# A change to a kernel

A Trainium2 kernel in raw Bass. Each change is traced through the code before it is run; then its result is given, and at the end why.

## The inputs

The reference program's inputs, by name, type and shape:

~~~text
L0_attn_a_x: float32 [16, 256, 128]
L0_attn_a_A_log: float32 [4, 64]
L0_attn_a_Dp: float32 [4, 128]
L0_attn_a_W_in: float32 [4, 512, 128]
L0_attn_a_b_in: float32 [4, 512]
L0_attn_a_W_xp: float32 [4, 64, 256]
L0_attn_a_b_xp: float32 [4, 64]
L0_attn_a_W_dt: float32 [4, 128, 256]
L0_attn_a_b_dt: float32 [4, 128]
L0_attn_a_W_out: float32 [4, 128, 256]
L0_attn_a_b_out: float32 [4, 128]
L0_attn_a_W_qkv: float32 [4, 384, 128]
L0_attn_a_b_qkv: float32 [4, 384]
L0_attn_a_W_ao: float32 [4, 128, 128]
L0_attn_a_b_ao: float32 [4, 128]
L0_attn_a_g1: float32 [4, 128]
L0_attn_a_be1: float32 [4, 128]
L0_attn_a_g2: float32 [4, 128]
L0_attn_a_be2: float32 [4, 128]
L0_attn_a_W_f1: float32 [4, 512, 128]
L0_attn_a_b_f1: float32 [4, 512]
L0_attn_a_W_f2: float32 [4, 128, 512]
L0_attn_a_b_f2: float32 [4, 128]
L0_attn_b_Wq: float32 [128, 128]
L0_attn_b_bq: float32 [128]
L0_attn_b_Wk: float32 [128, 128]
L0_attn_b_bk: float32 [128]
L0_attn_b_Wv: float32 [128, 128]
L0_attn_b_bv: float32 [128]
L0_attn_b_Wo: float32 [128, 128]
L0_attn_b_bo: float32 [128]
L0_attn_b_sample_idx: int32 [35]
L0_ffn_router_w: float32 [128, 16]
L0_ffn_expert_bias: float32 [16]
L0_ffn_shared_w1: float32 [1, 128, 512]
L0_ffn_shared_w2: float32 [1, 128, 512]
L0_ffn_shared_w3: float32 [1, 512, 128]
L0_ffn_routed_w1: float32 [16, 128, 128]
L0_ffn_routed_w2: float32 [16, 128, 128]
L0_ffn_routed_w3: float32 [16, 128, 128]
~~~

## The kernel

This version passes the check below. Parts that the changes do not touch are left out, as marked.

~~~python
from contextlib import ExitStack
import concourse.bass as bass
from concourse import mybir
F32 = mybir.dt.float32
F32R = mybir.dt.float32r
I32 = mybir.dt.int32
ALU = mybir.AluOpType
ACT = mybir.ActivationFunctionType
AX = mybir.AxisListType
ds = bass.ds
P = 128
BATCH, SEQ, D = 16, 256, 128
TOK = BATCH * SEQ
CH = 512
NC = TOK // CH
LAYERS, STATES, HEADS, DH = 4, 64, 16, 8
# ... lines 17 to 34 left out
ROWS = 112
PICKS = TOP * HEADS
TILES = PICKS // ROWS
# ... lines 38 to 46 left out
for _name, _n in (("wq", D), ("wk", D), ("wv", D), ("wo", 2 * D), ("bvb", D), ("bq", 1), ("bk", 1), ("bo", 1),
# ... lines 48 to 54 left out
def build_program(nc, x_d, mw_d, xp_d, tw_d, w12_d, gw_d, idx_d, out_d):
    ctx = ExitStack()
    with ctx:
# ... lines 58 to 94 left out
        def T(name, k=0, n=None):
            a, m = TW[name]
            return tw[:, a + k:a + k + (m if n is None else n)]
# ... lines 98 to 171 left out
        before = at("before", [P, ntile], where=w)
# ... lines 173 to 200 left out
        sqh = at("sqh", [P, 2, P], F32R, where=w)
        sql = at("sql", [P, 2, P], F32R, where=w)
        skt = at("skt", [P, 2, SEQ], where=w)
        svx = at("svx", [P, 3, 2, D + 2], where=w)
        soh = at("soh", [P, 2, PICKS], F32R, where=w)
        soht = at("soht", [ROWS, 2, TILES, SEQ], F32R, where=w)
        sqbd = at("sqbd", [P, PICKS], where=w)
        spr = at("spr", [ROWS, TILES, SEQ], where=w)
        spt = at("spt", [P, 2 * TILES, ROWS], where=w)
        sobd = at("sobd", [ROWS, TILES, D], where=w)
        sobh = at("sobh", [ROWS, TILES, D], F32R, where=w)
        sobl = at("sobl", [ROWS, TILES, D], F32R, where=w)
        sctx = at("sctx", [P, SEQ], where=w)
        srr = at("srr", [ROWS, BATCH, SEQ], where=w)
        sxc = at("sxc", [P, 2, SEQ], where=w)
        rank_t = at("rank_t", [P, 2, 2, P], where=w)
        headrep = at("headrep", [P, ROWS // HEADS, HEADS], where=w)
        headrow = at("headrow", [ROWS, D], where=w)
        step16 = at("step16", [ROWS, ROWS // HEADS - 1], where=w)
        first7 = at("first7", [ROWS, TILES], where=w)
        row16 = at("row16", [ROWS, 1], where=w)
        rowrank = at("rowrank", [ROWS, TILES], where=w)
        steps35 = at("steps35", [P, TOP], where=w)
        smx = at("smx", [ROWS, TILES], where=w)
        snm = at("snm", [ROWS, TILES], where=w)
        srec = at("srec", [ROWS, TILES], where=w)
# ... lines 227 to 239 left out
        hmx = at("hmx", [P, 4, 2, HEADS], where=w)
        hrow = at("hrow", [P, 2, 2, SEQ], where=w)
        hhl = at("hhl", [P, 2, 2, HEADS], F32R, where=w)
# ... lines 243 to 252 left out
        headmask = at("headmask", [P, HEADS], where=w)
        kbd = at("kbd", [P, 2, HEADS, SC], where=w)
        qf = at("qf", [P, 2, SEQ], where=w)
        mxq = at("mxq", [P, 2, 2, HEADS], where=w)
        mall = at("mall", [P, 2, BATCH, HEADS], where=w)
# ... lines 258 to 264 left out
        ps = ctx.enter_context(nc.psum_tensor("ps", [P, 8, CH], F32))
# ... lines 266 to 268 left out
        rank_d = nc.dram_tensor("rank_scratch", (BATCH * HEADS, SEQ), F32, kind="Internal").ap()
        counted = {}
        def counter(name, n=1):
            s = sem(name)
            counted[s.name] = (s, n)
            return s
# ... lines 275 to 295 left out
        dve_step = sem("dve_step")
# ... lines 297 to 323 left out
        m2_exp = counter("m2_exp")
        m2_log = counter("m2_log")
        m2_pos = counter("m2_pos")
        m2_delta = counter("m2_delta")
        m2_uin = counter("m2_uin")
        m2_adisc = counter("m2_adisc")
        m2_scan = counter("m2_scan")
        m3_sum = counter("m3_sum")
        m3_y = counter("m3_y")
        m3_out = counter("m3_out")
        m3_skip = counter("m3_skip")
        m3_res = counter("m3_res")
        f_h = counter("f_h", 4)
        f_g = counter("f_g", 4)
        f_low = counter("f_low", 2)
        f_acc = counter("f_acc", 2)
        f_out = counter("f_out")
        add_res = counter("add_res")
        e_h = counter("e_h")
        e_g = counter("e_g")
        e_s = counter("e_s")
        e_m = counter("e_m")
        e_w = counter("e_w")
        e_hi = counter("e_hi")
        e_lo = counter("e_lo")
        e_xh = counter("e_xh")
        e_xl = counter("e_xl")
        e_ev = counter("e_ev")
        e_t = counter("e_t")
        e_out = counter("e_out")
        slots_in = [counter(f"slots_in{k}", 16) for k in range(2)]
        rows_out = [sem(f"rows_out{k}") for k in range(4)]
        hd_xs = counter("hd_xs")
        hd_qk = counter("hd_qk")
        hd_q = counter("hd_q", 2)
        hd_hi = counter("hd_hi")
        hd_parts = counter("hd_parts")
        hd_spill = counter("hd_spill", 16)
        hd_scat = counter("hd_scat", 64)
        hd_am = counter("hd_am", 16)
        hd_max = [counter(f"hd_max{k}", 8 - 4 * k) for k in range(2)]
        hd_red = counter("hd_red", 4)
        hd_mhi = counter("hd_mhi")
        hd_mlo = counter("hd_mlo")
        hd_tp = counter("hd_tp")
        hd_mt = counter("hd_mt")
        hd_mx = counter("hd_mx", 32)
        hd_sc = counter("hd_sc", 8)
        hd_exp = counter("hd_exp", 8)
        hd_vp = counter("hd_vp")
        hd_v = counter("hd_v")
        hd_pv = counter("hd_pv", 4)
        hd_raw = counter("hd_raw")
        hd_sel = counter("hd_sel")
        hd_ln = counter("hd_ln")
        hd_rec = counter("hd_rec")
        hd_on = counter("hd_on")
        hd_aop = counter("hd_aop")
        hd_ao = counter("hd_ao")
        hd_bp = counter("hd_bp")
        hd_bo = counter("hd_bo")
        b_kbd = counter("b_kbd")
        sb_qk = counter("sb_qk")
        sb_v = counter("sb_v")
        sb_ga = counter("sb_ga")
        sb_sc = counter("sb_sc", 3)
        sb_pt = counter("sb_pt", 3)
        sb_o = counter("sb_o")
        sb_cx = counter("sb_cx")
        sb_out = counter("sb_out")
        sb_k = counter("sb_k")
        sb_vx = counter("sb_vx")
        sb_exp = counter("sb_exp", TILES)
        sb_ptc = counter("sb_ptc", 3)
        sb_ctx = counter("sb_ctx")
        sb_ql = counter("sb_ql")
        sb_oh = counter("sb_oh")
        sb_qbd = counter("sb_qbd")
        sb_nm = counter("sb_nm")
        sb_oht = counter("sb_oht")
        sb_obd = counter("sb_obd")
        sb_obh = counter("sb_obh")
        sb_obl = counter("sb_obl")
        sb_xc = counter("sb_xc")
        sb_rank = sem("sb_rank")
        sb_mean = sem("sb_mean")
        rows_in = [sem(f"rows_in{k}") for k in range(2)]
        b_q = counter("b_q")
        b_qf = counter("b_qf")
        b_s = counter("b_s", 2)
        b_mx = counter("b_mx", 2)
        b_m = counter("b_m", 2)
        def nth(s, c, k=0):
            n = counted[s.name][1]
            return n * c + (n * CREDIT + k + 1)
        def every(s, c):
            n = counted[s.name][1]
            return n * c + n * (CREDIT + 1)
        SETUP, LN0, SPLIT, STAGE_A, LN_B, EXP_F2 = range(6)
        def passed(eng, n):
            eng.wait_ge(phase_done, 4 * n + 4)
        def gate(eng, n):
            eng.drain().then_inc(phase_done, 1)
# ... lines 427 to 432 stand in the diff
            return l * 2 + 4
        def in_block(n, c, k):
            return n * (SHARED * NC + BATCHES) + (c * SHARED + k)
        def in_batch(n, g):
            return g + (n * (SHARED * NC + BATCHES) + SHARED * NC)
        def in_chunk(n, c):
            return c + n * (NC + BATCHES)
        def in_batch_x(n, g):
            return g + (n * (NC + BATCHES) + NC)
        def shared_out(n, c):
            return c + n * 2 * NC
        def routed_out(n, c):
            return c + (n * 2 * NC + NC)
        def turned(n, at, slots=False, back=False):
            return at + (n * (2 * NC + BATCHES) + (NC if slots else NC + BATCHES if back else 0))
        def joined(n, c):
            return c + (n * NC + NC)
        def evicted(n, at):
            return at + n * (NC + BATCHES)
        def products(s, size, h):
            o = ps[:, 2 * s:2 * s + 2, :].rearrange("p a (b h n) -> p a b h n", b=2, h=2)
            return o[:, :, :, h, :] if size == 4 else o[:, 0, :, h, :] if size == 2 else o[:, 0, 0, h, :]
        def packed(t, size):
            o = t[:, 0:size * P]
            return (o.rearrange("p (a b n) -> p a b n", a=2, b=2) if size == 4 else
                    o.rearrange("p (b n) -> p b n", b=2) if size == 2 else o)
        def piece_of(g):
            return next(j for j, end in enumerate(PIECE_ENDS) if FIRSTS[g] + SIZES[g] <= end)
        def piece_landed(n, j):
            return every(slots_in[j % 2], n * (len(PIECES) // 2) + j // 2)
        def rows_sent(n, k, g):
            return 16 * (n * sum(SIZES[k::4]) + (sum(SIZES[k:g + 1:4]) if g >= 0 else 0))
        def routed_step(n, event):
            return 4 * n + 1 + ["chosen", "first_set", "rest_set", "owners_set"].index(event)
        def heads(eng, step, last):
            step(0, 0, first=True, second=True)
            step(1, 1, second=True)
            with eng.Fori(0, 2) as i:
                for k in range(4):
                    step(i * 4 + (2 + k), (2 + k) % 4)
            step(10, 2)
            step(11, 3)
            step(12, 0)
            step(13, 1, n3=False)
            step(14, 2, n2=False, n3=False)
            step(15, 3, n1=False, n2=False, n3=False)
            last()
        pe_steps = {0: 1, 1: 6, "samples": 3, "rows": 4}
        act_steps = {0: 3, 1: 4}
        block = ctx.enter_context(nc.Block())
        @block.sync
        def _(sp):
            for c in range(NC):
                sp.dma_start(res[:, c * CH:(c + 1) * CH], x_d[:, c * CH:(c + 1) * CH]).then_inc(chunk_in[c], 16)
            for s, n in counted.values():
                sp.sem_inc(s, CREDIT * n)
            def load_layer(l):
                sp.dma_start(mw[:, 0:MSPLIT], mw_d[ds(l, 1), :, 0:MSPLIT].rearrange("o p n -> (o p) n"))\
                  .then_inc(load_m, 16)
                for hb in range(2):
                    sp.dma_start(wxp[:, hb, :, hb * STATES:(hb + 1) * STATES],
                                 xp_d[ds(l, 1)].rearrange("o p k n -> (o p) k n")).then_inc(load_m, 16)
            def load_network(l):
                sp.dma_start(mw[:, MSPLIT:MCOLS], mw_d[ds(l, 1), :, MSPLIT:MCOLS].rearrange("o p n -> (o p) n"))\
                  .then_inc(load_f, 16)
            def load_attention(l):
                sp.dma_start(tw[:], tw_d[ds(l, 1)].rearrange("o p n -> (o p) n")).then_inc(load_t, 16)
            sp.dma_start(idx_i[:], idx_d).then_inc(load_i, 16)
            sp.dma_start(w12raw[:], w12_d).then_inc(load_g, 16)
            sp.wait_ge(setup_done, 1)
            load_layer(0)
            load_attention(0)
            load_network(0)
            sp.dma_start(gw[:], gw_d).then_inc(load_g, 16)
            def head_attention(l):
# ... lines 508 to 576 left out
            for b in range(BATCH):
                if b >= 2:
                    sp.wait_ge(rows_in[b % 2], 16 * (b // 2))
                sp.dma_start(srr[:, b, :], rank_d[b * HEADS:(b + 1) * HEADS, :].unsqueeze(0)
                             .broadcast_to([ROWS // HEADS, HEADS, SEQ])).then_inc(rows_in[b % 2], 16)
# ... lines 582 to 589 left out
        def _(pe):
# ... lines 591 to 726 left out
            def head_attention(l, part="middle"):
                def project_qk(b, bank=7):
                    mm(ps[:, bank, 0:SEQ], T("wq"), xa[:, ds(b * SEQ, SEQ)], start=True, stop=True)
                    mm(ps[:, bank, SEQ:CH], T("wk"), xa[:, ds(b * SEQ, SEQ)], start=True, stop=True).then_inc(hd_qk, 1)
                def project_v(b):
                    pe.wait_ge(hd_xs, nth(hd_xs, l * BATCH + b))
                    for t in range(2):
                        last = mm(ps[:, 7, t * P:(t + 1) * P], hxs[:, t * P:(t + 1) * P], T("wv"),
                                  start=True, stop=True)
                    last.then_inc(hd_vp, 1)
                def row(o, r, qt, bank=0):
                    j, g = ORDER[o] // 4, ORDER[o] % 4
                    return mm(ps[:, bank + o % 2, qt * SEQ:(qt + 1) * SEQ],
                              hqk[r][32 * g:32 * g + 24, j, 0, qt * P:(qt + 1) * P],
# ... lines 741 to 745 left out
                def first_rows(pair):
                    b, o = pair // 8, 2 * pair % HEADS
# ... lines 748 to 751 left out
                def score(s, r, kt):
                    j, g = s // 4, s % 4
                    return mm(ps[:, 2 + g, kt * SEQ:(kt + 1) * SEQ],
                              hqk[r][32 * g:32 * g + 26, j, 1, kt * P:(kt + 1) * P],
                              hqk[r][32 * g:32 * g + 26, j, 0, :], start=True, stop=True)
                def values(b, j, r):
# ... lines 758 to 762 left out
                    for kt in range(2):
                        for g in range(GROUPS):
                            last = mm(ps[32 * g:32 * g + 32, 6, (j // 2) * SEQ:(j // 2 + 1) * SEQ],
                                      hvx[r][:, kt, g, j, :], hpt[:, j, g, kt, :],
                                      start=j % 2 + kt == 0, stop=j % 2 + kt == 2)
                    last.then_inc(hd_pv, 1)
                def maxima(b):
                    pe.wait_ge(hd_mlo, nth(hd_mlo, l * BATCH + b))
                    for qt in range(2):
                        last = nc.tensor.transpose(ps[0:32, 7, qt * P:(qt + 1) * P],
                                                   hhl[:, qt].bitcast(F32).rearrange("p x h -> p (x h)"), ident[:])
# ... lines 774 to 778 left out
                def out(b):
                    pe.wait_ge(hd_on, nth(hd_on, l * BATCH + b))
                    for x in range(2):
                        last = mm(ps[:, 7, 0:SEQ], T("wo", x * D, D), hon[:, x, :], start=x == 0, stop=x == 1)
                    last.then_inc(hd_aop, 1)
                def value_bias():
                    for x in range(2):
                        last = mm(ps[:, 7, 0:1], T("wo", x * D, D), T("bv", x, 1), start=x == 0, stop=x == 1)
# ... lines 787 to 898 left out
            def tokens(n):
                for c in range(NC):
                    bank = (0, 1, 2, 3, 7)[c % 5]
                    pe.wait_ge(e_ev, nth(e_ev, evicted(n, max(c - 5, -1))))
                    for t in range(4):
                        last = nc.tensor.transpose(ps[:, bank, t * P:(t + 1) * P],
# ... lines 905 to 912 left out
            def shared(n):
                pe.wait_ge(w3_set, 2 * n + 2)
                pe.wait_ge(e_ev, nth(e_ev, evicted(n, NC - 1)))
                def up(c, u, k):
# ... lines 917 to 923 left out
                    for bank, wh, wl, done in ((0, w1h, w1l, e_h), (2, w2h, w2l, e_g)):
                        o = ps[:, bank + s, :]
# ... lines 926 to 992 left out
                pe.wait_ge(e_out, nth(e_out, shared_out(n, NC - 1)))
                turn(0)
                own = {0: up(0)}
                turn(1)
                for g in range(BATCHES):
                    flip(g)
                    if g + 1 < BATCHES:
                        own[g + 1] = up(g + 1)
                    if g + 2 < BATCHES:
                        turn(g + 2)
                    down(g, *own[g])
            def collect(n, c):
                if c > 1:
                    pe.wait_ge(e_out, nth(e_out, routed_out(n, c - 2)))
                pe.wait_ge(add_res, nth(add_res, joined(n, c)))
                for t in range(4):
                    last = nc.tensor.transpose(ps[:, 6 + c % 2, t * P:(t + 1) * P], yback[:, c, 0, t, :], ident[:])
                last.then_inc(e_t, 1)
            def collected(c):
                if c == 0:
                    collect(0, 0)
                if c < NC - 1:
                    collect(0, c + 1)
                pe.wait_ge(e_out, nth(e_out, routed_out(0, c)))
            def experts(n):
                tokens(n)
                prefix(n)
                shared(n)
                routed(n)
                if n:
                    for c in range(NC):
                        collect(n, c)
            def choose():
                pe.wait_ge(gathered, 1)
                for g in range(2):
                    last = mm(ps[:, g, 0:8 * SC], T("wk"), xg[:, 8 * g:8 * g + 8, :], start=True, stop=True)
                last.then_inc(pe_step, 1)
                pe.wait_ge(sampled, 2)
                def project(b, u):
                    pe.wait_ge(b_qf, nth(b_qf, b - 2))
                    mm(ps[:, u, 0:SEQ], T("wq"), streams[:, ds(b * SEQ, SEQ)], start=True, stop=True).then_inc(b_q, 1)
                def sequence(b, u):
                    pe.wait_ge(b_qf, nth(b_qf, b))
                    pe.wait_ge(b_kbd, nth(b_kbd, b))
                    for qt in range(2):
                        pe.wait_ge(b_m, nth(b_m, b - 1, qt))
                        for g in range(2):
                            last = mm(ps[:, 2 + 2 * qt + g, 0:8 * SC], qf[:, u, qt * P:(qt + 1) * P],
                                      kbd[:, u, 8 * g:8 * g + 8, :], start=True, stop=True)
                        last.then_inc(b_s, 1)
                def rows(g):
                    pe.wait_ge(b_m, every(b_m, 8 * g + 7))
                    for qt in range(2):
                        last = nc.tensor.transpose(ps[:, 6, (2 * g + qt) * P:(2 * g + qt + 1) * P],
                                                   mall[:, qt, 8 * g:8 * g + 8, :], ident[:])
                    last.then_inc(pe_step, 1)
                project(0, 0)
                project(1, 1)
                with pe.Fori(0, BATCH // 4) as i:
                    for u in range(2):
                        sequence(i * 2 + u, u)
                        project(i * 2 + (u + 2), u)
                for b in range(BATCH // 2, BATCH):
                    sequence(b, b % 2)
                    if b + 2 < BATCH:
                        project(b + 2, b % 2)
                    if b == BATCH // 2:
                        rows(0)
                rows(1)
                pe.wait_ge(pool_step, cleared(LAYERS - 1) + 6)
                nc.tensor.transpose(ps[0:ROWS, 3, 0:P], headrep[:].rearrange("p r h -> p (r h)"), ident[:])\
                  .then_inc(sb_rank, 1)
                pe.wait_ge(sb_mean, 1)
                mm(ps[:, 4, 0:BATCH], T("wv"), xsum[:], start=True, stop=True).then_inc(sb_rank, 1)
            def sparse():
                def project_qk(b):
                    pe.wait_ge(sb_ql, nth(sb_ql, b - 1))
                    pe.wait_ge(sb_k, nth(sb_k, b - 1))
                    for qt in range(2):
                        at0 = b * SEQ + qt * P
                        mm(ps[:, 0, qt * P:(qt + 1) * P], xa[:, at0:at0 + P], T("wq"), start=True, stop=True)
                    mm(ps[:, 0, SEQ:CH], T("wk"), xa[:, b * SEQ:(b + 1) * SEQ], start=True, stop=True).then_inc(sb_qk, 1)
                def project_v(b):
                    pe.wait_ge(sb_xc, nth(sb_xc, b))
                    pe.wait_ge(sb_vx, nth(sb_vx, b - 1))
                    pe.wait_ge(sb_ctx, nth(sb_ctx, b - 3))
                    for kt in range(2):
                        last = mm(ps[:, 1, kt * P:(kt + 1) * P], sxc[:, b % 2, kt * P:(kt + 1) * P], T("wv"), start=True,
                                  stop=True)
                    last.then_inc(sb_v, 1)
                def gather(b):
# ... lines 1084 to 1098 stand in the diff
                                  skt[:, b % 2, :], start=True, stop=True)
                        if t in (1, 3, 4):
                            last.then_inc(sb_sc, 1)
                def turn(b):
                    s = score_bank(b)
                    for x in range(3):
                        pe.wait_ge(sb_exp, nth(sb_exp, b, min(2 * x + 1, TILES - 1)))
                        for j in range(4 * x, min(4 * x + 4, 2 * TILES)):
                            t, kt = j // 2, j % 2
                            last = nc.tensor.transpose(ps[:, s + x, (j % 4) * ROWS:(j % 4 + 1) * ROWS],
                                                       spr[:, t, kt * P:(kt + 1) * P], ident[0:ROWS, 0:ROWS])
                        last.then_inc(sb_pt, 1)
                def values(b):
                    s = score_bank(b)
# ... lines 1113 to 1120 stand in the diff
                    pe.wait_ge(sb_obl, nth(sb_obl, b))
                    pe.wait_ge(sb_oht, nth(sb_oht, b))
                    pe.wait_ge(hd_ao, nth(hd_ao, LAYERS * BATCH + b - 1))
                    if b == 0:
                        pe.wait_ge(sb_vx, nth(sb_vx, 2))
                    for t in range(TILES):
                        mm(ps[:, bank, 0:SEQ], sobh[:, t, :], soht[:, b % 2, t, :], start=t == 0, stop=False)
                        last = mm(ps[:, bank, 0:SEQ], sobl[:, t, :], soht[:, b % 2, t, :], start=False,
                                  stop=t == TILES - 1)
                    last.then_inc(sb_cx, 1)
                def out(b, bank=1, at0=0):
                    pe.wait_ge(sb_ctx, nth(sb_ctx, b))
                    if b + 3 < BATCH:
                        pe.wait_ge(sb_vx, nth(sb_vx, b + 3))
                    mm(ps[:, bank, at0:at0 + SEQ], T("wo", 0, D), sctx[:], start=True, stop=True).then_inc(sb_out, 1)
                project_qk(0)
                project_v(0)
                pe.wait_ge(mask_ready, 1)
                for g in range(2):
                    for qt in range(2):
                        last = nc.tensor.transpose(ps[:, 2, (2 * g + qt) * P:(2 * g + qt + 1) * P],
                                                   mwork[:, g, qt * P:(qt + 1) * P], ident[:])
                last.then_inc(sb_rank, 1)
                for b in range(BATCH + 1):
                    if b < BATCH:
                        gather(b)
                    if b >= 1:
                        turn(b - 1)
                    if b + 1 < BATCH:
                        project_qk(b + 1)
                    if b >= 2:
                        context(b - 2)
                    if b < BATCH:
                        scores(b)
                    if b + 1 < BATCH:
                        project_v(b + 1)
                    if b >= 1:
                        values(b - 1)
                    if b >= 2:
                        out(b - 2)
                return lambda: context(BATCH - 1, 7), lambda: out(BATCH - 1, 7, SEQ)
            gate(pe, SETUP)
            norm(0, res, ready=lambda c: pe.wait_ge(chunk_in[c], 16), hooks={"apart": None})
            gate(pe, LN0)
            gate(pe, SPLIT)
            with pe.Fori(0, LAYERS) as l:
                pe.wait_ge(load_m, l * 48 + 48)
                pe.sem_inc(waited, 1)
                m1(l)
                m2(l)
                m3(l)
                pe.wait_ge(load_t, l * 16 + 16)
                begin = head_attention(l, "begin")
                norm(l * 2 + 1, xa, ready=lambda c: pe.wait_ge(m3_res, nth(m3_res, l * NC + c)),
                     hooks={(0, 2): begin[0], (1, 0): begin[1], (1, 2): begin[2]})
                pe.wait_ge(ln_unit, every(ln_unit, l * (2 * NC) + (2 * NC - 1)))
                head_attention(l)
                end = head_attention(l, "end")
                norm(l * 2 + 2, xa, ready=lambda c: pe.wait_ge(hd_ao, nth(hd_ao, l * BATCH + c * 2 + 1)),
                     hooks={(0, 0): end[0], (0, 1): end[1]})
                pe.wait_ge(load_f, l * 16 + 16)
                pe.sem_inc(waited, 1)
                f(l)
            gate(pe, STAGE_A)
            pe.wait_ge(load_g, 32)
            norm(9, res, ready=lambda c: pe.wait_ge(add_res, nth(add_res, c)), hooks=routers(9))
            router(9, NC - 2)()
            router(9, NC - 1)()
            experts(0)
            norm(10, res, ready=collected, hooks={"apart": None})
            gate(pe, LN_B)
            pe.wait_ge(load_t, (LAYERS + 1) * 16)
            choose()
            last = sparse()
            norm(11, res, ready=lambda c: pe.wait_ge(hd_ao, nth(hd_ao, LAYERS * BATCH + (c * 2 + 1 if c != 1 else BATCH - 2))),
# ... lines 1196 to 1201 left out
        def _(act):
# ... lines 1203 to 1288 left out
            def head_attention(l, part="middle"):
                def evac_qk(b, bank=7):
# ... lines 1291 to 1293 left out
                    for a, bias in enumerate(("bq", "bk")):
                        A(hqk32[:, a, :], ps[:, bank, a * SEQ:(a + 1) * SEQ], ACT.Identity, bias=T(bias)).then_inc(hd_q, 1)
# ... lines 1296 to 1359 left out
                A(hbo[:], ps[:, 7, 0:1], ACT.Identity, bias=T("bo")).then_inc(hd_bo, 1)
# ... lines 1361 to 1365 left out
            def experts(n):
                act.wait_ge(pe_step, pe_steps[n])
                A(sg[:].rearrange("p t e -> p (t e)"), ps[:, 6, :], ACT.Sigmoid).then_inc(act_step, 1)
                for c in range(NC):
                    bank = (0, 1, 2, 3, 7)[c % 5]
                    act.wait_ge(e_t, nth(e_t, turned(n, c)))
                    rows = ps[:, bank, :].rearrange("p (t d) -> p t d", t=4)
# ... lines 1373 to 1423 left out
            def sparse():
                def evacuate(b):
                    act.wait_ge(sb_qk, nth(sb_qk, b))
                    act.wait_ge(sb_ga, nth(sb_ga, b - 1))
                    A(sqh[:].rearrange("p t n -> p (t n)"), ps[:, 0, 0:SEQ], ACT.Copy)
                    act.wait_ge(sb_sc, nth(sb_sc, b - 2, 2))
                    A(skt[:, b % 2, :], ps[:, 0, SEQ:CH], ACT.Identity, bias=T("bk")).then_inc(sb_k, 1)
# ... lines 1431 to 1434 left out
                def exps(b):
# ... lines 1436 to 1438 left out
                    for t in range(TILES):
                        A(spr[:, t, :], ps[0:ROWS, s + t // 2, (t % 2) * SEQ:(t % 2 + 1) * SEQ], ACT.Exp,
                          bias=snm[:, t:t + 1], scale=QSCALE).then_inc(sb_exp, 1)
                def turned_out(b):
                    s = score_bank(b)
                    act.wait_ge(sb_o, nth(sb_o, b - 1))
                    for x, n in enumerate((4, 4, 2)):
                        act.wait_ge(sb_pt, nth(sb_pt, b, x))
                        A(spt[:, 4 * x:4 * x + n, :].rearrange("p j n -> p (j n)"), ps[:, s + x, 0:n * ROWS], ACT.Copy)\
                            .then_inc(sb_ptc, 1)
                def high(b):
                    act.wait_ge(sb_obd, nth(sb_obd, b))
                    act.wait_ge(sb_cx, nth(sb_cx, b - 1))
                    A(sobh[:], sobd[:], ACT.Copy).then_inc(sb_obh, 1)
                def context(b, bank=1):
                    act.wait_ge(sb_cx, nth(sb_cx, b))
                    act.wait_ge(sb_out, nth(sb_out, b - 1))
                    A(sctx[:], ps[:, bank, 0:SEQ], ACT.Identity, bias=vmean[:, b:b + 1]).then_inc(sb_ctx, 1)
# ... lines 1457 to 1504 left out
            for g in range(2):
                A(ksg[:, 8 * g:8 * g + 8, :], ps[:, g, 0:8 * SC].rearrange("p (b s) -> p b s", s=SC), ACT.Identity,
                  bias=T("bk")).then_inc(sampled, 1)
            with act.Fori(0, BATCH // 2) as i:
                for u in range(2):
# ... lines 1510 to 1512 left out
                    A(qf[:, u, :], ps[:, u, 0:SEQ], ACT.Identity, bias=T("bq")).then_inc(b_qf, 1)
            act.wait_ge(sb_rank, 2)
            A(vmean[:], ps[:, 4, 0:BATCH], ACT.Identity, bias=T("bv", 0, 1), scale=1.0 / SEQ)
# ... lines 1516 to 1519 left out
        def _(dve):
# ... lines 1521 to 1654 left out
            def head_attention(l, part="middle"):
# ... lines 1656 to 1661 left out
                def two_maxima(b, o, r, bank=0):
# ... lines 1663 to 1665 left out
                    V.tensor_reduce(hmx[:, r].rearrange("p t (g j) -> p g t j", j=4)[:, g:g + 2, :, j],
                                    ps[:, bank:bank + 2, :].rearrange("p x (t k) -> p x t k", t=2), AX.X, ALU.max)\
# ... lines 1668 to 1673 left out
                def evac_qk(b):
# ... lines 1675 to 1677 left out
                    V.tensor_tensor(hqk32[:], ps[:, 7, :].rearrange("p (a n) -> p a n", a=2),
                                    T("bq", 0, 2).unsqueeze(2).broadcast_to([P, 2, SEQ]), ALU.add).then_inc(hd_q, 2)
# ... lines 1680 to 1709 left out
                for pair in range(12):
                    two_maxima(pair // 8, 2 * pair % HEADS, pair // 8, 2 * (pair % 3))
# ... lines 1712 to 1854 left out
            def choose():
# ... lines 1856 to 1858 left out
                V.tensor_scalar(xmean[:], xsum[:], 1.0 / SEQ, None, ALU.mult).then_inc(sb_mean, 1)
                dve.wait_ge(pool_step, cleared(LAYERS - 1) + 2)
                link(V.tensor_reduce(row16[:], step16[:], AX.X, ALU.add))
                link(V.tensor_tensor(rowrank[:], first7[:], row16[:].broadcast_to([ROWS, TILES]), ALU.add))
                dve.wait_ge(column_taken, SAMPLES)
                link(V.tensor_reduce(mxq[:, 0, 0, :].rearrange("p (b o) -> p b o", o=1), xg[:, :, 0:SAMPLES], AX.X,
                                     ALU.add))
                V.tensor_scalar(xg[:, :, SAMPLES], mxq[:, 0, 0, :], 1.0 / SAMPLES, None, ALU.mult)\
                    .then_inc(gathered, 1)
                def sequence(b, u):
                    for qt in range(2):
                        s = ps[:, 2 + 2 * qt:4 + 2 * qt, 0:8 * SC].rearrange("p g (h s) -> p g h s", s=SC)
                        dve.wait_ge(b_s, nth(b_s, b, qt))
                        dve.wait_ge(b_m, nth(b_m, b - 1, qt))
                        V.tensor_reduce(mxq[:, u, qt, :].rearrange("p (g h) -> p g h", g=2), s[:, :, :, 0:SAMPLES],
                                        AX.X, ALU.max).then_inc(b_mx, 1)
                        dve.wait_ge(b_mx, nth(b_mx, b, qt))
                        V.tensor_tensor(mall[:, qt, ds(b, 1), :].rearrange("p o (g h) -> p (o g) h", g=2),
                                        mxq[:, u, qt, :].rearrange("p (g h) -> p g h", g=2),
                                        s[:, :, :, SAMPLES], ALU.subtract).then_inc(b_m, 1)
                def rows(g):
                    dve.wait_ge(pe_step, pe_steps["rows"] + g)
                    V.tensor_copy(mwork[:, g, :], ps[:, 6, g * SEQ:(g + 1) * SEQ])
                    link(V.tensor_copy(mrow[:, g, :], ps[:, 6, g * SEQ:(g + 1) * SEQ]))
                def eight(g, rnd):
                    link(V.max(mtop[:, g, :], mwork[:, g, :]))
                    if 8 * rnd + 8 < TOP:
                        link(V.match_replace(mwork[:, g, :], mtop[:, g, :], mwork[:, g, :], -3.0e38))
                def needed(g):
                    least = mtop[:, g, (TOP - 1) % 8:(TOP - 1) % 8 + 1]
                    V.tensor_scalar(mgt[:, g, :], mrow[:, g, :], least, None, ALU.is_gt)
                    link(V.tensor_scalar(meq[:, g, :], mrow[:, g, :], least, None, ALU.is_equal))
                    V.tensor_reduce(mneed[:, g:g + 1], mgt[:, g, :], AX.X, ALU.add)
                    link(V.tensor_tensor_scan(mcum[:, g, :], meq[:, g, :], meq[:, g, :], 0.0, ALU.add, ALU.max))
                    link(V.tensor_scalar(mneed[:, g:g + 1], mneed[:, g:g + 1], -1.0, float(TOP), ALU.mult, ALU.add))
                def ranked(g):
                    link(V.scalar_tensor_tensor(mcum[:, g, :], mcum[:, g, :], mneed[:, g:g + 1], meq[:, g, :],
                                                ALU.is_le, ALU.mult))
                    link(V.tensor_tensor(mwork[:, g, :], mgt[:, g, :], mcum[:, g, :], ALU.add))
                    link(V.tensor_tensor_scan(mcum[:, g, :], mwork[:, g, :], mwork[:, g, :], 0.0, ALU.add, ALU.max))
                    return V.tensor_tensor(mwork[:, g, :], mwork[:, g, :], mcum[:, g, :], ALU.mult)
                rounds = (TOP + 7) // 8
                with dve.Fori(0, BATCH // 4) as i:
                    for u in range(2):
                        sequence(i * 2 + u, u)
                for b in range(BATCH // 2, BATCH):
                    sequence(b, b % 2)
                    step = b - BATCH // 2
                    if step == 0:
                        rows(0)
                    if step < rounds:
                        eight(0, step)
                    if step == rounds:
                        needed(0)
                    if step == rounds + 1:
                        ranked(0)
                rows(1)
                for rnd in range(rounds):
                    eight(1, rnd)
                needed(1)
                ranked(1).then_inc(mask_ready, 1)
                dve.wait_ge(sb_rank, 2)
                V.tensor_copy(headrow[:], ps[0:ROWS, 3, 0:P])
            def sparse():
                def low(b):
                    dve.wait_ge(sb_k, nth(sb_k, b))
                    V.tensor_tensor(sql[:].rearrange("p t n -> p (t n)"), ps[:, 0, 0:SEQ],
                                    sqh[:].rearrange("p t n -> p (t n)").bitcast(F32), ALU.subtract).then_inc(sb_ql, 1)
                def pick(b):
                    dve.wait_ge(sb_ga, nth(sb_ga, b - 1))
                    rank = rank_t[:, b // 8, :, (b % 8) * HEADS:(b % 8 + 1) * HEADS]
                    V.tensor_tensor(soh[:].rearrange("p t (r h) -> p t r h", h=HEADS),
                                    rank.unsqueeze(2).broadcast_to([P, 2, TOP, HEADS]),
                                    steps35[:].unsqueeze(1).unsqueeze(3).broadcast_to([P, 2, TOP, HEADS]),
                                    ALU.is_equal).then_inc(sb_oh, 1)
                def queries(b):
# ... lines 1935 to 1944 stand in the diff
                    dve.wait_ge(rows_in[b % 2], 16 * (b // 2 + 1))
                    dve.wait_ge(sb_cx, nth(sb_cx, b - 2))
                    V.tensor_tensor(soht[:, b % 2], srr[:, b, :].unsqueeze(1).broadcast_to([ROWS, TILES, SEQ]),
                                    rowrank[:].unsqueeze(2).broadcast_to([ROWS, TILES, SEQ]), ALU.is_equal)\
                        .then_inc(sb_oht, 1)
                def maxima(b):
                    s = score_bank(b)
                    for x, n in enumerate((2, 2, 1)):
                        dve.wait_ge(sb_sc, nth(sb_sc, b, x))
                        last = V.tensor_reduce(smx[:, 2 * x:2 * x + n],
                                               ps[0:ROWS, s + x, 0:n * SEQ].rearrange("p (t k) -> p t k", k=SEQ), AX.X,
                                               ALU.max)
                    link(last)
                    V.tensor_scalar(snm[:], smx[:], -QSCALE, None, ALU.mult).then_inc(sb_nm, 1)
                def divided(b):
# ... lines 1960 to 1966 stand in the diff
                                                      ALU.mult)
                    last.then_inc(sb_obd, 1)
                def low_part(b):
                    dve.wait_ge(sb_obh, nth(sb_obh, b))
                    V.tensor_tensor(sobl[:], sobd[:], sobh[:].bitcast(F32), ALU.subtract).then_inc(sb_obl, 1)
                def add(b, bank=1, at0=0):
                    dve.wait_ge(sb_out, nth(sb_out, b))
                    V.scalar_tensor_tensor(res[:, b * SEQ:(b + 1) * SEQ], ps[:, bank, at0:at0 + SEQ], T("bo"),
                                           res[:, b * SEQ:(b + 1) * SEQ], ALU.add, ALU.add).then_inc(hd_ao, 1)
                low(0)
                dve.wait_ge(sb_rank, 3)
                link(V.tensor_copy(rank_t[:].rearrange("p g t n -> p (g t n)"), ps[:, 2, :]))
                pick(0)
                for b in range(BATCH + 1):
                    if b < BATCH:
                        queries(b)
                    if b + 1 < BATCH:
                        pick(b + 1)
                    if b >= 1:
                        places(b - 1)
                    if b + 1 < BATCH:
                        low(b + 1)
                    if b < BATCH:
                        maxima(b)
                    if b >= 1:
                        divided(b - 1)
                    if b >= 2:
                        add(b - 2)
                    if b >= 1:
                        low_part(b - 1)
                return lambda: add(BATCH - 1, 7, SEQ)
            V.memset(acol[:, 3:4], EPS)
            V.memset(acol[:, 4:5], 0.0)
            gate(dve, SETUP)
            norm(0, xa)
            gate(dve, LN0)
            indices()
            for n, (h_, l_) in enumerate(((w1h, w1l), (w2h, w2l))):
                dve.wait_ge(act_step, n + 1)
                V.tensor_tensor(l_.rearrange("p k n -> p (k n)"), w12raw[:, n, :],
                                h_.rearrange("p k n -> p (k n)").bitcast(F32), ALU.subtract)
            gate(dve, SPLIT)
            for u in range(2):
                parts(u, u, mxh, mxl, m1_xh, m1_xl, u)
            with dve.Fori(0, LAYERS) as l:
                dve.wait_ge(load_m, l * 48 + 48)
                dve.sem_inc(waited, 1)
                m1(l)
                m2(l)
                m3(l)
                dve.wait_ge(load_f, l * 16 + 16)
                dve.sem_inc(waited, 1)
                dve.wait_ge(load_t, l * 16 + 16)
                dve.sem_inc(waited, 1)
                norm(l * 2 + 1, gain=("g1", "be1"), hooks={"apart": None})
                head_attention(l)
                end = head_attention(l, "end")
                norm(l * 2 + 2, gain=("g2", "be2"),
                     hooks={(0, 2): end[0],
                            (1, 0): lambda: f_parts(l, 0), (1, 1): lambda: f_parts(l, 1)})
                f(l)
            gate(dve, STAGE_A)
            norm(9, xa, added=True)
            dve.wait_ge(load_g, 32)
            experts(0)
            norm(10, xa, hooks={("before", (c - 3) // 4, (c - 3) % 4): lambda c=c: add_back(0, c) for c in range(4, NC)})
            gate(dve, LN_B)
            dve.wait_ge(load_t, (LAYERS + 1) * 16)
            choose()
            norm(11, xa, hooks={(0, 0): sparse()})
            experts(1)
            gate(dve, EXP_F2)
        @block.gpsimd
        def _(pool):
            G_ = nc.gpsimd
# ... lines 2042 to 2207 left out
            G_.iota(first7[:], pattern=[[ROWS // HEADS, TILES]], base=1, channel_multiplier=0,
# ... lines 2209 to 2211 left out
            G_.affine_select(out=step16[:], in_=step16[:], compare_op=ALU.is_ge, fill=0.0, base=-HEADS,
                             pattern=[[-HEADS, ROWS // HEADS - 1]], channel_multiplier=1).then_inc(pool_step, 1)
# ... lines 2214 to 2219 left out
            G_.affine_select(out=headmask[:], in_=headmask[:], compare_op=ALU.is_ge, fill=0.0, base=0,
                             pattern=[[-DH, HEADS]], channel_multiplier=1).then_inc(pool_step, 1)
            pool.wait_ge(pool_step, cleared(LAYERS - 1) + 4)
            G_.affine_select(out=headmask[:], in_=headmask[:], compare_op=ALU.is_ge, fill=0.0, base=DH - 1,
                             pattern=[[DH, HEADS]], channel_multiplier=-1).then_inc(pool_step, 1)
            pool.wait_ge(pool_step, cleared(LAYERS - 1) + 5)
            G_.tensor_copy(headrep[:], headmask[:].unsqueeze(1).broadcast_to([P, ROWS // HEADS, HEADS])).then_inc(pool_step, 1)
            pool.wait_ge(sampled, 2)
            with pool.Fori(0, BATCH // 2) as i:
                for u in range(2):
                    b = i * 2 + u
                    pool.wait_ge(b_s, nth(b_s, b - 2, 1))
                    G_.tensor_tensor(kbd[:, u], ksg[:, ds(b, 1), :].broadcast_to([P, HEADS, SC]),
                                     headmask[:].unsqueeze(2).broadcast_to([P, HEADS, SC]), ALU.mult)\
# ... lines 2234 to 2242 left out
def kernel(**inputs):
# ... lines 2244 to 2254 left out
    def blocks(w):
        return w.T.reshape(-1, P, w.shape[0]).transpose(1, 0, 2)
    def columns(v):
        return v.reshape(-1, P).T
# ... lines 2259 to 2261 left out
    for l in range(LAYERS):
        fill(mws[l], MW, win=m["W_in"][l].T, wdt=blocks(m["W_dt"][l]), wout=blocks(m["W_out"][l]), wf1=m["W_f1"][l].T,
# ... lines 2264 to 2267 left out
        wq, wk, wv = (m["W_qkv"][l][k * D:(k + 1) * D].T for k in range(3))
        bq, bk, bv = (m["b_qkv"][l][k * D:(k + 1) * D] for k in range(3))
        slots = np.arange(D).reshape(4, 4, DH).transpose(1, 0, 2).ravel()
        wo, bo = np.zeros((4, 32, 2, D), np.float32), np.zeros((4, 32, 2), np.float32)
        wo[:, :16] = m["W_ao"][l].T.reshape(4, 2, 16, D).transpose(0, 2, 1, 3)
        bo[:, :16] = bv.reshape(4, 2, 16).transpose(0, 2, 1)
        fill(tws[l], TW, wq=wq[:, slots], wk=wk[:, slots], wv=wv, wo=wo, bq=bq[slots], bk=bk[slots], bo=m["b_ao"][l],
             bv=bo)
    mws[LAYERS], xps[LAYERS] = mws[LAYERS - 1], xps[LAYERS - 1]
    fill(tws[LAYERS], TW, wq=b["Wq"].T, wk=b["Wk"].T, wv=b["Wv"].T, wo=np.concatenate([b["Wo"].T, np.zeros((D, D), np.float32)], 1),
         bq=b["bq"], bk=b["bk"], bo=b["bo"], bv=np.stack([b["bv"], b["bv"]], 1), bvb=np.broadcast_to(b["bv"], (P, D)))
# ... lines 2279 to 2283 left out
    arrays = {
        "x_in": np.ascontiguousarray(m["x"].reshape(TOK, D).T), "mw_in": mws, "xp_in": xps, "tw_in": tws,
# ... lines 2286 to 2293 left out
    return r.results[0]["out"].T.reshape(BATCH, SEQ, D)
~~~

## The check

Each version is built for the chip and then run in the instruction-level simulator with its race detector on. The run must end, and the outputs must be finite and agree with the reference within bounds. A version can fail by a data race, a semaphore race, a deadlock, NaN or inf, wrong values, a read of memory that it has not written, or a refusal by the build. The simulator fills memory that was never written with NaN and refuses most reads of bytes that still belong to an earlier tile.

## Change 1, to the kernel above

~~~diff
--- before.py
+++ after.py
@@ -427,6 +427,7 @@
             passed(eng, n)
         def sum_bank(c):
             return 4 - 4 * (c % 2)
+        VALUE_STEP, PICK_AT = 190, 384
         def score_bank(b):
             return 2 + 3 * (b % 2)
         def cleared(l):
@@ -1084,15 +1085,17 @@
                     s = score_bank(b)
                     pe.wait_ge(sb_ql, nth(sb_ql, b))
                     pe.wait_ge(sb_oh, nth(sb_oh, b))
-                    pe.wait_ge(sb_obd, nth(sb_obd, b - 2))
-                    for bank, at0, n in ((s, 0, 4 * ROWS), (s + 1, 4 * ROWS, ROWS)):
+                    pe.wait_ge(sb_ptc, nth(sb_ptc, b - 2, 2))
+                    for bank, to, at0, n in ((s + 2, 0, 0, 4 * ROWS), (s + 1, PICK_AT, 4 * ROWS, ROWS)):
                         for qt in range(2):
-                            mm(ps[:, bank, 0:n], sqh[:, qt, :], soh[:, qt, at0:at0 + n], start=qt == 0, stop=False)
-                            last = mm(ps[:, bank, 0:n], sql[:, qt, :], soh[:, qt, at0:at0 + n], start=False, stop=qt == 1)
+                            mm(ps[:, bank, to:to + n], sqh[:, qt, :], soh[:, qt, at0:at0 + n], start=qt == 0, stop=False)
+                            last = mm(ps[:, bank, to:to + n], sql[:, qt, :], soh[:, qt, at0:at0 + n], start=False,
+                                      stop=qt == 1)
                     last.then_inc(sb_ga, 1)
                 def scores(b):
                     s = score_bank(b)
                     pe.wait_ge(sb_qbd, nth(sb_qbd, b))
+                    pe.wait_ge(sb_obd, nth(sb_obd, b - 2))
                     pe.wait_ge(sb_k, nth(sb_k, b))
                     for t in range(TILES):
                         last = mm(ps[0:ROWS, s + t // 2, (t % 2) * SEQ:(t % 2 + 1) * SEQ], sqbd[:, t * ROWS:(t + 1) * ROWS],
@@ -1113,8 +1116,9 @@
                     pe.wait_ge(sb_ptc, nth(sb_ptc, b, 2))
                     pe.wait_ge(sb_vx, nth(sb_vx, b))
                     for t in range(TILES):
+                        bank, at0 = s + t * VALUE_STEP // CH, t * VALUE_STEP % CH
                         for kt in range(2):
-                            last = mm(ps[0:ROWS, s + t // 2, (t % 2) * SEQ:(t % 2) * SEQ + D + 1], spt[:, 2 * t + kt, :],
+                            last = mm(ps[0:ROWS, bank, at0:at0 + D + 1], spt[:, 2 * t + kt, :],
                                       svx[:, b % 3, kt, 0:D + 1], start=kt == 0, stop=kt == 1)
                     last.then_inc(sb_o, 1)
                 def context(b, bank=1):
@@ -1935,10 +1939,10 @@
                     s = score_bank(b)
                     dve.wait_ge(sb_ga, nth(sb_ga, b))
                     dve.wait_ge(sb_sc, nth(sb_sc, b - 1, 2))
-                    for bank, at0, n in ((s, 0, 4 * ROWS), (s + 1, 4 * ROWS, ROWS)):
+                    for bank, to, at0, n in ((s + 2, 0, 0, 4 * ROWS), (s + 1, PICK_AT, 4 * ROWS, ROWS)):
                         last = V.scalar_tensor_tensor(
                             sqbd[:, at0:at0 + n].rearrange("p (r h) -> p r h", h=HEADS),
-                            ps[:, bank, 0:n].rearrange("p (r h) -> p r h", h=HEADS), T("bq"),
+                            ps[:, bank, to:to + n].rearrange("p (r h) -> p r h", h=HEADS), T("bq"),
                             headmask[:].unsqueeze(1).broadcast_to([P, n // HEADS, HEADS]), ALU.add, ALU.mult)
                     last.then_inc(sb_qbd, 1)
                 def places(b):
@@ -1960,7 +1964,8 @@
                     s = score_bank(b)
                     dve.wait_ge(sb_o, nth(sb_o, b))
                     dve.wait_ge(sb_obl, nth(sb_obl, b - 1))
-                    o = ps[0:ROWS, s:s + 3, :].rearrange("p x n -> p (x n)").rearrange("p (t n) -> p t n", n=SEQ)
+                    o = ps[0:ROWS, s:s + 2, :].rearrange("p x n -> p (x n)")[:, 0:TILES * VALUE_STEP]\
+                        .rearrange("p (t n) -> p t n", n=VALUE_STEP)
                     link(V.reciprocal(srec[:].unsqueeze(2), o[:, 0:TILES, D:D + 1]))
                     for t in range(TILES):
                         last = V.scalar_tensor_tensor(sobd[:, t, :], o[:, t, 0:D], srec[:, t:t + 1], headrow[:], ALU.mult,
~~~

### Trace

**Step 1. Hunks.**
- New constants VALUE_STEP = 190 and PICK_AT = 384.
- `gather(b)`: the 448-column product moves from bank s to s+2. The 112-column product stays in bank s+1 but moves to columns 384:496. The wait on `sb_obd` of b-2 becomes a wait on `sb_ptc` of b-2, third count.
- `scores(b)`: gains the `sb_obd` wait of b-2.
- `values(b)`: tile t goes to flat column 190t from bank s, width 129.
- `queries(b)`: reads the two products at their new places.
- `divided(b)`: reads banks s and s+1 with stride 190.

**Step 2. Geometry.** The name `steps35` and `for x, n in enumerate((2, 2, 1))` give TOP = 35, so PICKS = 560 and TILES = 5. `values` tiles start at 0, 190, 380, 570 and 760. With CH = 512 these are bank s at 0:129, 190:319 and 380:509, and bank s+1 at 58:187 and 248:377. No output crosses a bank. The 112-column product takes 384:496 of bank s+1, and the 448-column product takes 0:448 of bank s+2. In `divided`, `[:, 0:TILES * VALUE_STEP]` is 950 of 1024 columns, cut into 5 × 190. Tile t reads 190t to 190t+127 and its sum at 190t+128, matching the writer. Addresses and shapes agree.

**Step 3. `queries` against `gather`.** Both use the tuple `((s + 2, 0, 0, 4 * ROWS), (s + 1, PICK_AT, 4 * ROWS, ROWS))`. DVE waits `sb_ga` of b, raised by the last gather matmul, and PE completes matmuls in order. The STT reads one PSUM tensor; headmask and `T("bq")` are in SBUF. The operands are legal.

**Step 4. Accumulation bits.** Does a `start=True` break an open group? In gather each product is a run of four matmuls, the first with start. The bank s+2 group closes before the bank s+1 group begins. In `values` each tile closes its two-matmul group before the next starts, so clearing the bits of the bank harms no partial sum. `scores` uses single-matmul groups. No sum is lost.

**Step 5. First trips: new first users of banks.** For b = 0, s = 2, so gather writes banks 4 and 3. Bank 4 held `ps[:, 4, 0:BATCH]`, read by ACT into vmean. Gather waits `sb_ql` of 0, which follows `sb_k` of 0 from a later ACT instruction, and ACT is strict FIFO. Bank 3 was read into headrow by DVE before `pick(0)`, whose `sb_oh` gather waits for. Bank 2 now gets its first sparse product from `scores(0)`. That waits `sb_qbd` of 0, which DVE issues after the rank_t copy. For b = 1 the banks are 7 and 6. Bank 6 was last read by DVE's `rows(1)`, ahead of `pick`. Bank 7's earlier use lies before the LN_B gate in the printed order, though the norm body is left out. Nothing here fails on the printed lines.

**Step 6. Bank s+2 on reuse.** Gather(2) writes bank 4. Batch 0 used it for score tile 4, then for transposes x = 2, copied out by ACT as the third `sb_ptc` increment. The new wait, nth(sb_ptc, 0, 2), demands exactly that count. `values` no longer writes this bank and `divided` no longer reads it. This half of the product is properly guarded.

**Step 7. Bank s+1 on reuse.** Is anything left that holds gather(2) behind `divided(0)`? Both touch bank 3. PE order in iteration 1 is gather(1), turn(0), project_qk(2), scores(1), project_v(2), values(0). The conditions `b >= 2` skip context and out, so gather(2) comes directly after values(0). Its waits are:
- `sb_ql` of 2, raised by low(2);
- `sb_oh` of 2, raised by pick(2);
- `sb_ptc` of 0, third count, already required by values(0).

DVE order in iteration 1 is queries(1), pick(2), places(0), low(2), maxima(1), divided(0). Both DVE increments needed by gather(2) come before divided(0), so neither proves that it is finished. Every earlier PE wait precedes values(0), while divided(0) starts only on `dve.wait_ge(sb_o, nth(sb_o, b))`, raised by values(0). No earlier wait can therefore imply that the read is over.

**Step 8. Do the accesses conflict?** divided(0) reads partitions 0:112, bank 3, columns 58:187 and 248:377. Gather(2) writes partitions 0:128, bank 3, columns 384:496. The bytes are disjoint, so no value is overwritten. The Trainium skill's PSUM page says protection must be by bank × quadrant: a TensorE write and a VectorE read of one bank and quadrant raise `PSUM_COLLISION` even at disjoint columns, and the reader can get wrong data. All four quadrants are shared here.

**Step 9. Timing.** Both sides are released by the end of values(0). DVE does one reciprocal, then five STTs, tiles 3 and 4 of them in bank 3, and the reciprocal reads it too. PE runs four matmuls of 448 columns into bank 4, then four of 112 into bank 3. If DVE still has maxima(1) ahead, its reads move later. Nothing separates the two streams.

**Step 10. Middle and last trips.** For b = 8, out(5) sits between values(6) and gather(8) and waits `sb_vx` of 8. The ACT loop is left out, so whether high(6) precedes that increment is unknown. That could order later trips but cannot help b = 2, where there is no `out`. For b = 3, out(0) waits `sb_vx` of 3, the same unknown. At b = 15, gather writes banks 7 and 6, also after an `out`.

**Step 11. The moved wait.** `scores(b)` overwrites banks s to s+2, and `pe.wait_ge(sb_obd, nth(sb_obd, b - 2))` guards them against divided(b-2). It also waits `sb_qbd` of b, so the picks have been read. DVE issues divided(b-2) in iteration b-1 without needing gather(b) or anything that PE issues after it, so no cycle forms. `turn` and `values` keep their waits.

**Step 12. Weighing.** Addresses, accumulation flags, counts and progress hold. One fault remains. At gather(2), PE may write bank 3 while DVE's divided(0) reads the same bank and quadrants, with no semaphore between them; the removed `sb_obd` wait was that order. The values stay byte-exact in a byte view, so a checker blind to banks would pass this version. The forecast is a PSUM bank conflict reported as a data race, first at gather(2) against divided(0).

Verdict before the run: it fails with a data race (chance of passing: 27 in 100).

### Result

The version failed with a data race.

~~~text
PsumBankConflict: PSUM bank conflict (core 0): DVE READ(ps) and the earlier PE WRITE(ps) both use PSUM bank 3, partitions 0-31, and nothing orders them: the earlier instruction is PE instruction #9619 and engine DVE is only synchronized with PE instructions through #9611.
Prior Instruction I-6809 :  PE Matmult out=[dt.float32@ps_set+1920:[[4096, 128], [1, 112]]] in=[dt.float32r@soh_138_set+1008:[[1120, 128], [1, 112]], dt.float32r@sql_135_set+128:[[256, 128], [1, 128]]] start_tensor_calc=False stop_tensor_calc=True tile_size=(128, 128) tile_position=(0, 0)  update:S[sb_ga]++1
Current Instruction I-16262 : DVE Reciprocal wait:S[sb_obl]>=4 out=[dt.float32@srec_159_set:[[5, 112], [1, 5]]] in=[dt.float32@ps_set+1152:[[4096, 112], [190, 5]]]  update:S[dve_step]++1
~~~

## Trying a fix

Steps 7 and 8 found this fault: the matmul at +1920, column 384 of bank 3, is the pick product's last, unordered against the `Reciprocal` at +1152. Its 112 columns cannot join 448 in one 512-column bank; while it stays in bank s+1, which `divided(b - 2)` reads, that product alone needs the `sb_obd` wait.

~~~diff
--- before.py
+++ after.py
@@ -1088,4 +1088,6 @@
                     pe.wait_ge(sb_ptc, nth(sb_ptc, b - 2, 2))
                     for bank, to, at0, n in ((s + 2, 0, 0, 4 * ROWS), (s + 1, PICK_AT, 4 * ROWS, ROWS)):
+                        if bank == s + 1:
+                            pe.wait_ge(sb_obd, nth(sb_obd, b - 2))
                         for qt in range(2):
                             mm(ps[:, bank, to:to + n], sqh[:, qt, :], soh[:, qt, at0:at0 + n], start=qt == 0, stop=False)
~~~

The last multiply of `divided(b - 2)` raises `sb_obd` after all its PSUM reads, so the product in bank s+1 can only follow them, while the product in bank s+2 still needs only `sb_ptc`. `divided(b - 2)` needs nothing from `gather(b)` or from what PE issues after it, so the wait cannot close a cycle. The later wait in `scores` becomes redundant but harmless. The remaining risk is a hidden conflict in banks 4 or 7, whose left-out users could matter; it looks small. Chance of passing: 90 in 100.

The patched version passed the check.

The run confirms that the check accepts the restored wait; the patched version was not run on a chip. The patch cures the fault. It gives up overlap: PE stops before the bank s+1 product, holding `turn(b - 1)` too. The second product could instead follow `turn(b - 1)`, which was not run. "still needs only `sb_ptc`" is false: that product also waits for `sb_ql` and `sb_oh`.

## Why change 1 failed

The deciding rule is the one on the Trainium skill's PSUM page: guard by bank × quadrant, not by address. Before the change, the `sb_obd` wait of b-2 stood ahead of both products of `gather(b)`, so the value reads of `divided(b-2)` were over before either was written. An overlap in time would harm a chip too, with `PSUM_COLLISION` and wrong reads (not run).

The trace in hindsight. The forecast was right. Step 7 decided it by listing `gather(2)`'s waits and finding none on `divided(0)`; step 8 added the bank rule. The result confirms step 2's sizes: `[[5, 112], [1, 5]]` gives five tiles and 112 rows, and soh's partition step of 1120 is 2·560. Step 10 rests on left-out ACT lines, so whether later batches were ordered in the failing version stays open. Step 5's remark on bank 7 also rests on a left-out norm body; the patched version showed no conflict there.

To carry over. When a wait is moved past some PSUM writes, list every bank those writes still touch and find what orders each against the earlier reads and writes of that bank by other engines. Between two engines, disjoint columns of one bank and quadrant do not count as separate.
